# A change to a kernel

A Trainium2 kernel in Tile. Each change is traced through the code before it is run; then its result is given, and at the end why.

## The inputs

The reference program's inputs, by name, type and shape:

~~~text
x: float32 [16, 100, 256]
ctx_768: float32 [16, 361, 192]
L0_attn_w_qkvff: float32 [1280, 256]
L0_attn_w_gated: float32 [256, 256]
L0_attn_b_gated: float32 [256]
L0_attn_w_proj: float32 [256, 256]
L0_attn_b_proj: float32 [256]
L0_attn_gn_w: float32 [256]
L0_attn_gn_b: float32 [256]
L0_attn_w_ff: float32 [256, 512]
L0_attn_rms_w: float32 [256]
L0_xattn_Wq: float32 [256, 256]
L0_xattn_bq: float32 [256]
L0_xattn_Wk: float32 [192, 256]
L0_xattn_bk: float32 [256]
L0_xattn_Wv: float32 [192, 256]
L0_xattn_bv: float32 [256]
L0_xattn_Wo: float32 [256, 256]
L0_xattn_bo: float32 [256]
L0_ffn_Wg: float32 [8, 256]
L0_ffn_W1: float32 [8, 512, 256]
L0_ffn_W2: float32 [8, 512, 256]
L0_ffn_W3: float32 [8, 256, 512]
L1_attn_W_in: float32 [256, 4256]
L1_attn_conv_w: float32 [2176, 1, 4]
L1_attn_conv_b: float32 [2176]
L1_attn_A_log: float32 [32]
L1_attn_D_param: float32 [32]
L1_attn_dt_bias: float32 [32]
L1_attn_norm_w: float32 [2048]
L1_attn_W_out: float32 [2048, 256]
L1_xattn_Wq: float32 [256, 1024]
L1_xattn_Wk: float32 [192, 1024]
L1_xattn_Wv: float32 [192, 1024]
L1_xattn_Wo: float32 [1024, 256]
L1_xattn_bo: float32 [256]
L1_ffn_rhs: float32 [256, 256]
~~~

## The kernel

This version passes the check below. Parts that the changes do not touch are left out, as marked.

~~~python
from contextlib import ExitStack
import numpy as np
import concourse.bass as bass
import concourse.tile as tile
from concourse import mybir
from concourse._compat import with_exitstack
F32 = mybir.dt.float32
BF16 = mybir.dt.bfloat16
AF = mybir.ActivationFunctionType
ALU = mybir.AluOpType
AX = mybir.AxisListType
P = 128
B = 16
T = 100
C = 256
G = 4
NG = B // G
GT = G * T
CTX = 361
CC = 192
KTILES = [(0, 128), (128, 128), (256, 105)]
EPS = 1e-5
MAGIC = 12582912.0
PV = {}
_n = 0
# ... lines 26 to 28 left out
]:
    PV[_name] = (_n, _n + _w)
    _n += _w
PV_N = _n
RV = {}
_n = 0
for _name, _w in [("b_proj", 256), ("bo0", 256), ("bo1", 256), ("A_log", 32), ("dt_bias", 32)]:
# ... lines 36 to 43 stand in the diff
    ("wq", 1024), ("wk", 1024), ("wv", 512), ("ff1", 1024), ("wg", 512), ("wp", 512), ("ff2", 1024),
    ("tabq", 400), ("tabk", 400), ("fold", 128), ("decay", 1600),
    ("xq", 512), ("xk", 384), ("xv", 512), ("xo", 512),
# ... lines 47 to 54 stand in the diff
    shape[axis] = n
    return v.to_broadcast(shape)
class Net:
    def __init__(self, ctx, tc, a):
        self.tc, self.nc, self.a = tc, tc.nc, a
        pool = lambda name, bufs, **kw: ctx.enter_context(tc.tile_pool(name=name, bufs=bufs, **kw))
# ... lines 61 to 67 stand in the diff
        shape = [P, 2, 512] if tag == "sc" else [P, 512]
        return self.psum.tile(shape, F32, tag=tag, name=tag)
    def load_constants(self):
# ... lines 71 to 76 stand in the diff
            nc.sync.dma_start(x, a["x"][g * G : (g + 1) * G].rearrange("b t c -> t b c"))
            self.x.append(x)
        self.pv = const.tile([P, PV_N], F32, tag="pv", name="pv")
        nc.sync.dma_start(self.pv, a["pvec"])
        self.rv = const.tile([P, RV_N], F32, tag="rv", name="rv")
        nc.gpsimd.dma_start(self.rv, a["rvec"].to_broadcast([P, RV_N]))
        self.eps = const.tile([P, 1], F32, tag="eps", name="eps")
        nc.vector.memset(self.eps, EPS)
        self.ones = const.tile([P, P], F32, tag="ones", name="ones")
        nc.vector.memset(self.ones, 1.0)
    def c(self, name):
        lo, hi = CN[name]
        return self.cn[:, lo:hi]
    def v(self, name, i=0, rows=P):
        lo, _ = PV[name]
        return self.pv[:rows, lo + i : lo + i + 1]
    def row(self, name):
        lo, hi = RV[name]
        return self.rv[:T, lo:hi]
    def ident(self, n):
        return self.cn[:n, :n]
    def mm(self, out, pairs):
        for i, (lhsT, rhs) in enumerate(pairs):
            self.nc.tensor.matmul(out, lhsT, rhs, start=i == 0, stop=i == len(pairs) - 1)
    def transposed(self, x, out, scale=None):
        nc = self.nc
        for k in range(2):
            pt = self.ps("tr")
            for b in range(G):
                nc.tensor.transpose(
                    pt[:, b * T : (b + 1) * T], x[:, b, k * P : (k + 1) * P], self.ident(T)
                )
            if scale is None:
                nc.scalar.copy(out[:, k, :], pt[:, :GT])
            else:
                nc.vector.tensor_scalar(out[:, k, :], pt[:, :GT], self.v(scale, k), None, ALU.mult)
    def layernorm(self, r):
        nc, small = self.nc, self.small
        mv = small.tile([T, G, 2], F32, tag="ln_mv", name="ln_mv")
        for b in range(G):
            st = small.tile([T, 6], F32, tag="ln_st", name="ln_st")
            nc.vector.bn_stats(st, r[:, b, :])
            nc.vector.bn_aggr(mv[:, b, :], st)
        rstd = small.tile([T, G], F32, tag="ln_rstd", name="ln_rstd")
        nc.scalar.activation(rstd, mv[:, :, 1], AF.Sqrt, bias=self.eps[:T])
        nc.vector.reciprocal(rstd, rstd)
        for b in range(G):
            nc.vector.tensor_scalar(
                r[:, b, :], r[:, b, :], mv[:, b, 0:1], rstd[:, b : b + 1], ALU.subtract, ALU.mult
            )
    def plus_row(self, x, name):
# ... lines 128 to 139 stand in the diff
                eng.dma_start(
                    to.rearrange("p (k n) -> p k n", k=k), dram.rearrange("(k p) n -> p k n", p=rows)
                )
        put("wq", 2, a["l0_wq"], nc.sync)
        put("wk", 2, a["l0_wk"], nc.gpsimd)
        put("tabq", None, a["tabq"], nc.sync)
        put("tabk", None, a["tabk"], nc.gpsimd)
        put("fold", None, a["fold"], nc.gpsimd)
        put("wv", 2, a["l0_wv"], nc.sync)
        put("ff1", 2, a["l0_ff1"], nc.gpsimd)
        put("wg", 2, a["l0_wg"], nc.sync)
        put("decay", None, a["decay"], nc.gpsimd, rows=T)
        put("wp", 2, a["l0_wp"], nc.sync)
        put("ff2", 4, a["l0_ff2"], nc.gpsimd)
        put("xq", 2, a["x0_wq"], nc.sync)
# ... lines 155 to 167 stand in the diff
    def retention(self, pool, g):
        nc, small, x = self.nc, self.small, self.x[g]
        sq = pool.tile([T, G, C], F32, tag="tok", bufs=3, name="sq")
        nc.gpsimd.tensor_tensor(sq, x, x, ALU.mult)
        inv = small.tile([T, G], F32, tag="inv", name="inv")
        nc.vector.tensor_reduce(inv, sq, AX.X, ALU.add)
        nc.vector.tensor_scalar(inv, inv, 1.0 / C, 1e-16, ALU.mult, ALU.max)
        nc.scalar.activation(inv, inv, AF.Sqrt)
        nc.vector.reciprocal(inv, inv)
        xn = pool.tile([T, G, C], F32, tag="tok", bufs=3, name="xn")
        nc.vector.tensor_tensor(xn, x, bc(inv, 2, C), ALU.mult)
        xT = pool.tile([P, 2, GT], F32, tag="xT", bufs=3, name="xT")
        self.transposed(x, xT)
        xnT = pool.tile([P, 2, GT], F32, tag="xT", bufs=3, name="xnT")
# ... lines 182 to 184 left out
        for i in range(4):
            for name, out in (("wq", qT), ("wk", kT)):
                pq = self.ps("mm")
# ... lines 188 to 192 left out
                if name == "wq":
                    to = out[:, i, :]
                else:
                    to = pool.tile([P, GT], F32, tag="kraw", name="kraw")
# ... lines 197 to 202 left out
            pk = self.ps("tr")
            lo, hi = L0["fold"]
# ... lines 205 to 207 left out
        for h in range(2):
            pv = self.ps("mm")
            for b in range(2):
                at = (2 * h + b) * T
# ... lines 212 to 218 left out
            pf = self.ps("mm")
# ... lines 220 to 225 left out
        for i in range(2):
            pg = self.ps("mm")
# ... lines 228 to 233 left out
        for h in range(2):
            py = self.ps("mm")
            for b in range(2):
                at = (2 * h + b) * T
                for p in range(2):
                    sc = self.ps("sc")
# ... lines 240 to 286 left out
        for k in range(2):
            pt = self.ps("tr")
# ... lines 289 to 297 left out
        r = self.xp.tile([T, G, C], F32, tag="x", name="r")
        for h in range(2):
            po = self.ps("mm")
            for b in range(2):
                at = (2 * h + b) * T
                self.mm(
                    po[:T, b * C : (b + 1) * C],
                    [(ff[:, k, at : at + T], self.w("ff2", k)) for k in range(4)]
                    + [(yT[:, k, at : at + T], self.w("wp", k)) for k in range(2)],
                )
            two = slice(2 * h, 2 * h + 2)
            nc.vector.tensor_tensor(
                r[:, two, :], po[:T, :].rearrange("t (b c) -> t b c", b=2), xb[:, two, :], ALU.add
            )
        nc.gpsimd.tensor_tensor(r, r, x, ALU.add)
        self.layernorm(r)
        self.x[g] = r
# ... lines 315 to 321 stand in the diff
            queries(0)
# ... lines 323 to 328 stand in the diff
                if n < n_quads:
                    scores(b, quad)
                    if b + 1 < B:
                        ahead = prepare(b + 1, quad)
                if n >= depth:
                    behind = values(*divmod(n - depth, 4))
                for i in range(max(len(ahead), len(behind))):
                    for steps in (ahead, behind):
                        if i < len(steps):
                            steps[i]()
                if n < n_quads:
# ... lines 340 to 347 stand in the diff
        return ct
    def project(self, outs, wide, halves):
        for out, (lhsT, rhs) in zip(outs, wide):
            self.nc.tensor.matmul(out, lhsT, rhs, start=True, stop=False)
        for out, (lhsT, rhs) in zip(outs, halves):
            self.nc.tensor.matmul(out, lhsT, rhs, start=False, stop=True)
    def probs_transposed(self, probs, pT, k, evict):
        k0, n = KTILES[k]
        pt = self.ps("tr")
        for h in range(4):
            self.nc.tensor.transpose(
                pt[:n, h * T : (h + 1) * T], probs[:, h, k0 : k0 + n], self.ident(T)
            )
        evict(pT[:n, k, :], pt[:n, :GT])
    def inverse(self, pool, den, width):
        self.nc.vector.reciprocal(den, den)
        n = den.shape[1]
        wide = pool.tile([T, n, width], F32, tag="wide", name="wide")
        self.nc.gpsimd.tensor_copy(wide, bc(den, 2, width))
        return wide.rearrange("t n w -> t (n w)")
    def start_cross0(self, pool):
        nc = self.nc
        self.v0 = [
            pool.tile([P, 3, 8, 48], F32, tag=f"v{n}", bufs=1, name="v0") for n in range(2)
# ... lines 372 to 374 left out
        lo, _ = PV["bv"]
        po = self.ps("mm")
        self.mm(
            po[:T, :C],
            [(self.pv[:, lo + k : lo + k + 1].to_broadcast([P, T]), self.w("xo", k)) for k in range(2)],
        )
        lo, hi = RV["bo0"]
        nc.vector.tensor_tensor(self.rv[:T, lo:hi], po[:T, :C], self.rv[:T, lo:hi], ALU.add)
    def cross0(self, pool):
# ... lines 384 to 390 stand in the diff
            qT = pool.tile([P, 2, 2, GT], F32, tag="qT", name="qT")
            for i in range(2):
                pq = self.ps("mm")
                self.mm(
                    pq[:, :GT], [(self.w("xq", k, i * P, (i + 1) * P), xT[:, k, :]) for k in range(2)]
                )
                for e in range(2):
                    nc.vector.tensor_scalar(
                        qT[:, i, e, :], pq[:, :GT], self.v("bq", i), self.v("mask", e), ALU.add, ALU.mult
                    )
            qTs[g] = qT
        def keys(b):
            ct, kT = ctx[b], kTs[b]
            pk = [self.ps("mm") for _ in range(2)]
            self.project(
                [pk[i][:, :CTX] for i in range(2)],
                [(wk[:, i * P : (i + 1) * P], ct[:, 0, :]) for i in range(2)],
# ... lines 408 to 414 left out
        def sources(b, tiles):
            ct, v = ctx[b], self.v0[b % 2]
            pv = [self.ps("mm") for _ in tiles]
            rows = [slice(KTILES[k][0], sum(KTILES[k])) for k in tiles]
            self.project(
                [p[: KTILES[k][1], :C] for p, k in zip(pv, tiles)],
                [(ct[:, 0, at], wv[:, :C]) for at in rows],
                [
                    (ct[64 * i : 64 * i + 64, 1, at], wv[64 * i : 64 * i + 64, C:])
                    for i, at in enumerate(rows)
                ],
            )
            for p, k in zip(pv, tiles):
                n = KTILES[k][1]
                nc.scalar.copy(
# ... lines 430 to 432 left out
        def prepare(b, part):
            if part == 0:
                ctx[b] = self.load_context(pool, b)
                kTs[b] = pool.tile([P, 2, CTX], F32, tag="kT", name="kT")
                return [lambda: keys(b)]
            return [lambda: sources(b, (0, 1)), lambda: sources(b, (2,))] if part == 2 else []
        def scores(b, quad):
            if quad == 0:
# ... lines 441 to 447 stand in the diff
            for h in range(4):
                strip = slice(32 * h, 32 * h + 32)
                nc.tensor.matmul(
                    sc[h // 2][:T, h % 2, :CTX], qTs[g][strip, i, e, at : at + T], kTs[b][strip, i, :],
                    start=True, stop=True,
                )
            for h in range(4):
                nc.vector.tensor_scalar(
                    s[:, h, :], sc[h // 2][:T, h % 2, :CTX], -1e4, 1e4, ALU.max, ALU.min,
                    accum_out=top[:, h : h + 1],
                )
            nc.gpsimd.tensor_scalar(s, s, 1e4, -1e4, ALU.min, ALU.max)
        def weigh(b, quad):
            i, e = quad // 2, quad % 2
            s, top = probs[b, quad], tops.pop((b, quad))
# ... lines 463 to 468 left out
        def values(b, quad):
# ... lines 470 to 474 left out
                    pos[i] = self.ps("mm")
# ... lines 476 to 486 left out
                    ons[b] = pool.tile([P, 2, T], F32, tag="on", name="on")
# ... lines 488 to 496 left out
        def finish(b):
            g, at = b // G, b % G * T
            if b % G == 0:
                oTs[g] = pool.tile([P, 2, GT], F32, tag="oT", name="oT")
            wide = self.inverse(pool, dens.pop(b), 16)
            pt = self.ps("tr")
            for i in range(2):
                nc.tensor.transpose(
                    pt[:, i * T : (i + 1) * T], wide[:, i * P : (i + 1) * P], self.ident(T)
                )
            nc.vector.tensor_tensor(
                oTs[g][:, :, at : at + T], pt[:, : 2 * T].rearrange("p (i t) -> p i t", i=2),
                ons.pop(b), ALU.mult,
            )
            if b % G == G - 1:
# ... lines 512 to 518 stand in the diff
        for h in range(2):
            po = self.ps("mm")
            for b in range(2):
                at = (2 * h + b) * T
                self.mm(po[:T, b * C : (b + 1) * C], [(lhsT(at), rhs) for lhsT, rhs in pairs])
            two = slice(2 * h, 2 * h + 2)
            nc.vector.tensor_tensor(
# ... lines 526 to 632 stand in the diff
        pd = self.ps("mm")
        for b in range(G):
            self.mm(
                pd[:T, b * 32 : (b + 1) * 32],
                [(xT[:, k, b * T : (b + 1) * T], self.w_in[:, k, 4224:4256]) for k in range(2)],
            )
        v = tile_("dt_v")
        nc.vector.tensor_tensor(
            v, pd[:T, : 32 * G].rearrange("t (b h) -> t b h", b=G), bc(self.row("dt_bias"), 1, G), ALU.add
        )
        u, w, one, ln = tile_("dt_u"), tile_("dt_w"), tile_("dt_one"), tile_("dt_ln")
        nc.vector.scalar_tensor_tensor(u, v, -1.0, v, ALU.mult, ALU.min)
        nc.scalar.activation(u, u, AF.Exp)
        nc.vector.tensor_scalar(w, u, 1.0, None, ALU.add)
        nc.scalar.activation(ln, w, AF.Ln)
        nc.vector.tensor_scalar(one, w, 1.0, None, ALU.is_equal)
        nc.vector.scalar_tensor_tensor(w, w, -1.0, one, ALU.add, ALU.add)
        nc.vector.tensor_tensor(ln, ln, one, ALU.add)
# ... lines 651 to 659 left out
        nc.scalar.activation(acc, pc, AF.Identity, bias=bias, scale=w(3))
# ... lines 661 to 668 left out
    def mamba(self, pool, g):
        nc, small, x = self.nc, self.small, self.x[g]
        xT = pool.tile([P, 2, GT], F32, tag="xT", name="xT")
# ... lines 672 to 675 left out
        for j in range(2):
            pc = self.ps("mm")
            at = 4096 + 64 * j
            self.mm(pc[:64, :GT], [(self.w_in[:, k, at : at + 64], xT[:, k, :]) for k in range(2)])
            acc = pool.tile([64, GT], F32, tag=f"bc{j}", name="bct")
# ... lines 681 to 686 left out
        pg = self.ps("tr")
        for b in range(G):
            at = slice(b * T, (b + 1) * T)
            nc.tensor.matmul(pg[:T, at], bct[0][:, at], bct[1][:, at], start=True, stop=True)
        gm = pool.tile([T, G, T], F32, tag="gm", name="gm")
        upper, lower = self.c("upper")[:T], self.c("lower")[:T]
# ... lines 693 to 697 left out
        for block in range(4):
            xcs, szs = [], []
            for i in range(4 * block, 4 * block + 4):
                pc = self.ps("mm")
# ... lines 702 to 707 left out
                pz = self.ps("mm")
# ... lines 709 to 716 left out
            for i, xc, sz in zip(range(4 * block, 4 * block + 4), xcs, szs):
                heads = slice(2 * i, 2 * i + 2)
                pt = self.ps("tr")
# ... lines 720 to 731 left out
                for hh in range(2):
                    nc.gpsimd.tensor_tensor(
                        seg[:, :, hh, :], bc(dta[:, :, 2 * i + hh], 2, T), bc(upper, 1, G), ALU.mult
                    )
                sc = self.ps("sc")
                for j in range(2):
                    nc.tensor.matmul(
                        sc[:T, j, :GT], lower,
# ... lines 740 to 743 left out
                nc.scalar.activation(
                    m.rearrange("s (j b) h t -> s j (b h t)", j=2), sc[:T, :, :GT], AF.Exp, scale=-1.0
                )
                nc.vector.tensor_tensor(m, m, bc(gm, 2, 2), ALU.mult)
                py = self.ps("tr")
                for b in range(G):
                    for hh in range(2):
                        nc.tensor.matmul(
# ... lines 752 to 758 stand in the diff
                nc.vector.tensor_tensor(y, y, sz, ALU.mult)
                if i == 0:
                    nc.gpsimd.tensor_tensor(ssq, y, y, ALU.mult)
                else:
                    y2 = pool.tile([P, GT], F32, tag="y2", name="y2")
                    nc.gpsimd.tensor_tensor(y2, y, y, ALU.mult)
                    nc.gpsimd.tensor_tensor(ssq, ssq, y2, ALU.add)
                ys.append(y)
        pn = self.ps("tr")
        for b in range(G):
            nc.tensor.matmul(
                pn[:T, b : b + 1], ssq[:, b * T : (b + 1) * T], self.ones[:, :1], start=True, stop=True
            )
        rstd = small.tile([T, G], F32, tag="m_rstd", name="m_rstd")
        nc.scalar.activation(rstd, pn[:T, :G], AF.Sqrt, bias=self.eps[:T], scale=1.0 / 2048)
        nc.vector.reciprocal(rstd, rstd)
        r = self.xp.tile([T, G, C], F32, tag="x", name="r")
        for h in range(2):
            po = self.ps("mm")
            for b in range(2):
                at = (2 * h + b) * T
                self.mm(
                    po[:T, b * C : (b + 1) * C],
                    [(ys[i][:, at : at + T], self.w_out[:, i, :]) for i in range(16)],
                )
            for b in range(2):
                bb = 2 * h + b
                nc.vector.scalar_tensor_tensor(
                    r[:, bb, :], po[:T, b * C : (b + 1) * C], rstd[:, bb : bb + 1], x[:, bb, :],
                    ALU.mult, ALU.add,
# ... lines 789 to 801 stand in the diff
            else:
                self.x1[name] = w[:, :1536]
                nc.gpsimd.dma_start(self.x1[name], a[f"x1_{name}"])
            if n < 2:
                part = w[:, 2048:].rearrange("p (k n) -> p k n", k=4)
                nc.sync.dma_start(part, wo[:, 4 * n : 4 * n + 4, :])
                self.x1_wo += [part[:, k, :] for k in range(4)]
    def cross1(self, pool):
        nc, small = self.nc, self.small
        qTs, rs, ctx, kTs, vs, oTs, probs, dens = ({} for _ in range(8))
        wk, wv = self.x1["wk"], self.x1["wv"]
        def queries(g):
            x = self.x[g]
            xT = pool.tile([P, 2, GT], F32, tag="xT", name="xT")
            self.transposed(x, xT)
            qTs[g] = []
            for i in range(8):
                pq = self.ps("mm")
# ... lines 820 to 829 left out
            pk = [self.ps("mm") for _ in range(2)]
# ... lines 831 to 848 left out
            pv = [self.ps("mm") for _ in range(2)]
# ... lines 850 to 861 left out
        def prepare(b, part):
# ... lines 863 to 869 left out
        def scores(b, quad):
            g, at = b // G, slice(b % G * T, (b % G + 1) * T)
            top = small.tile([T, 4], F32, tag="top", name="top")
            s = pool.tile([T, 4, CTX], F32, tag="s", bufs=3, name="s")
            sc = [self.ps("sc") for _ in range(2)]
# ... lines 875 to 891 left out
        def weigh(b, quad):
# ... lines 893 to 895 left out
        def values(b, quad):
# ... lines 897 to 905 left out
                po = self.ps("tr")
# ... lines 907 to 920 left out
        def finish(b):
            g, oT = b // G, oTs.pop(b)
            po = self.ps("mm")
            self.mm(po[:T, :C], [(oT[:, k, :], self.x1_wo[k]) for k in range(8)])
            row = rs[g][:, b % G, :]
            nc.vector.tensor_tensor(row, po[:T, :C], row, ALU.add)
            if b % G == G - 1:
                self.close(rs[g], g)
        self.attend(scores, prepare, values, finish, queries, weigh, 2)
    def quantize_rhs(self, pool):
        nc, small = self.nc, self.small
# ... lines 932 to 934 left out
        nc.vector.tensor_copy(self.ident16, self.c("ident"))
        self.rhs_q = pool.tile([P, 2, C], BF16, tag="rhs_q", bufs=1, name="rhs_q")
        self.rhs_s = pool.tile([T, C], F32, tag="rhs_s", bufs=1, name="rhs_s")
        ps_s = self.ps("mm")
        for o in range(2):
            pt = self.ps("tr")
# ... lines 941 to 950 left out
            pb = self.psum.tile([P, 2, P], BF16, tag="tr", name="tr16")
# ... lines 952 to 960 left out
    def scales(self, src, rows, n):
        nc, small = self.nc, self.small
        scale = small.tile([rows, n], F32, tag="q_scale", name="q_scale")
        inv = small.tile([rows, n], F32, tag="q_inv", name="q_inv")
        nc.vector.tensor_reduce(scale, src, AX.X, ALU.max, apply_absolute_value=True)
# ... lines 966 to 968 left out
    def int8_product(self, pool, g):
# ... lines 970 to 980 left out
        for k in range(2):
            pt = self.psum.tile([P, G, T], BF16, tag="tr", name="tr16")
# ... lines 983 to 988 left out
        for h in range(2):
            po = self.ps("mm")
            for b in range(2):
                at = (2 * h + b) * T
                self.mm(
                    po[:T, b * C : (b + 1) * C],
                    [(qT[:, k, at : at + T], self.rhs_q[:, k, :]) for k in range(2)],
                )
            for b in range(2):
                bb = 2 * h + b
                nc.vector.scalar_tensor_tensor(
                    r[:, bb, :], po[:T, b * C : (b + 1) * C], scale[:, bb : bb + 1], self.rhs_s,
                    ALU.mult, ALU.mult,
                )
        nc.gpsimd.tensor_tensor(r, r, x, ALU.add)
        self.layernorm(r)
        self.x[g] = r
@with_exitstack
# ... lines 1007 to 1029 stand in the diff
            net.int8_product(pool, g)
            nc.sync.dma_start(out[g * G : (g + 1) * G].rearrange("b t c -> t b c"), net.x[g])
def _tables():
    f = np.float32
    out = {}
    consts = np.zeros((P, CN_N), f)
    consts[:, 0:128] = np.eye(P, dtype=f)
    i = np.arange(T)
# ... lines 1038 to 1043 stand in the diff
    power = np.arange(-T // 2, T - T // 2, dtype=f) / f(128)
    scale = (scale_vec[None, :] ** power[:, None]).astype(f)
    inv_freq = (f(1.0) / f(10000.0) ** (np.arange(half, dtype=f) / f(half))).astype(f)
    angle = np.arange(T, dtype=f)[:, None] * inv_freq[None, :]
    for name, sc in (("tabq", scale), ("tabk", f(1.0) / scale)):
        sin = np.repeat(np.sin(angle) * sc, 2, axis=1).T
        cos = np.repeat(np.cos(angle) * sc, 2, axis=1).T
        sin = np.where(np.arange(C)[:, None] % 2 == 0, -sin, sin)
        rows = np.stack([cos.reshape(16, 16, T), sin.reshape(16, 16, T)], axis=1)
        out[name] = np.ascontiguousarray(
            rows.reshape(4, P, T).transpose(1, 0, 2).reshape(P, 4 * T).astype(f)
        )
    r = np.arange(P)
    out["fold"] = ((r[:, None] // 32 == r[None, :] // 32) & (r[:, None] % 16 == r[None, :] % 16)).astype(f)
    gamma = f(1.0) - f(2.0) ** (f(-5.0) - np.arange(16, dtype=f))
    diff = i[None, :] - i[:, None]
    decay = gamma[:, None, None] ** np.maximum(diff, 0).astype(f)[None]
# ... lines 1061 to 1065 left out
def _columns(v, rows=P):
# ... lines 1067 to 1075 left out
def _layout(i):
# ... lines 1077 to 1080 left out
    rows = np.concatenate([h + r, h + (r ^ 1)], axis=1).reshape(-1)
# ... lines 1082 to 1119 left out
    rows = {
# ... lines 1121 to 1146 left out
~~~

## The check

Each version is built for the chip and then run in the instruction-level simulator with its race detector on. The run must end, and the outputs must be finite and agree with the reference within bounds. A version can fail by a data race, a semaphore race, a deadlock, NaN or inf, wrong values, a read of memory that it has not written, or a refusal by the build. The simulator fills memory that was never written with NaN and refuses most reads of bytes that still belong to an earlier tile. Tile gives a tile its slot at its first write; tiles of one tag take their slots in the order in which the code first writes them, while other ready work may be reordered; a deadlock over slots is found when the kernel is built. The race detector takes semaphore waits and drains, with what follows from them, as order. Queue order serves between TensorE's matmuls and transposes, except in the row-tile case below; on another engine it does not order a compute instruction's write after an earlier compute instruction's read, whatever the distance. It also counts as data races, when nothing orders them, two engines on one PSUM bank and 32-partition quadrant, reads included; two matmuls from different row tiles of one tiling mode into one bank and quadrant; and two Pool instructions in which different Q7 cores both read or both write the same 16 partitions, the cores being counted from each operand's start partition. A wait on an engine's compute instruction covers its earlier compute instructions. Most reads of SBUF or PSUM bytes last written under another tensor's name are refused, padding included.

## Change 1, to the kernel above

~~~diff
--- before.py
+++ after.py
@@ -36,8 +36,12 @@
     RV[_name] = (_n, _n + _w)
     _n += _w
 RV_N = _n
-CN = {"ident": (0, 128), "upper": (128, 228), "lower": (228, 328), "rev": (328, 336)}
-CN_N = 336
+CN = {"ident": (0, 128), "upper": (128, 228), "lower": (228, 328), "rev": (328, 336), "first": (336, 344),
+      "tile": (344, 376)}
+CN_N = 376
+N_TILES = (2 * B * T + 8 * 127) // P
+E_TILES = -(-B * T // P)
+ROWS = (7 * E_TILES + N_TILES) * P
 L0 = {}
 _n = 0
 for _name, _w in [
@@ -47,8 +51,8 @@
 ]:
     L0[_name] = (_n, _n + _w)
     _n += _w
-WA_N = 2 * 4256 + 16 * 256
-assert _n <= WA_N
+L0_N = _n
+X0 = L0["xq"][0]
 def bc(ap, axis, n):
     v = ap.unsqueeze(axis)
     shape = list(v.shape)
@@ -61,7 +65,7 @@
         self.const = pool("const", 1)
         self.xp = pool("x", 6)
         self.small = pool("small", 3)
-        self.wb = pool("wb", 3)
+        self.sent = {}
         self.psum = pool("psum", 2, space=bass.MemoryType.PSUM)
         self.load_constants()
     def ps(self, tag):
@@ -71,6 +75,10 @@
         nc, a, const = self.nc, self.a, self.const
         self.cn = const.tile([P, CN_N], F32, tag="cn", name="cn")
         nc.sync.dma_start(self.cn, a["consts"])
+        self.slots = const.tile([T, 2, B], mybir.dt.uint32, tag="slots", name="slots")
+        self.shares = const.tile([T, 2, B], F32, tag="shares", name="shares")
+        self.rank = const.tile([T, B + 1, 8], F32, tag="rank", name="rank")
+        self.rows = self.tc.dram_tile([ROWS, C], F32, name="rows")
         self.x = []
         for g in range(NG):
             x = self.xp.tile([T, G, C], F32, tag="x", name="x_in")
@@ -128,12 +136,13 @@
         out = self.xp.tile([T, G, C], F32, tag="x", name="x_row")
         self.nc.gpsimd.tensor_tensor(out, x, bc(self.row(name), 1, G), ALU.add)
         return out
-    def load_layer0(self, wa):
+    def load_layer0(self, pool, wx):
         nc, a = self.nc, self.a
-        self.w0 = wa.tile([P, WA_N], F32, tag="wa", name="w_layer0")
+        self.w0 = pool.tile([P, X0], F32, tag="w0", name="w_retention")
+        self.wx = wx.tile([P, L0_N - X0], F32, tag="wx", name="w_cross0")
         def put(name, k, dram, eng, rows=P):
             lo, hi = L0[name]
-            to = self.w0[:rows, lo:hi]
+            to = self.columns(lo, hi, rows)
             if k is None:
                 eng.dma_start(to, dram)
             else:
@@ -155,13 +164,24 @@
         put("xk", None, a["x0_wk"], nc.gpsimd)
         put("xv", None, a["x0_wv"], nc.sync)
         put("xo", 2, a["x0_wo"], nc.gpsimd)
+        nothing = pool.tile([P, 2048], F32, tag="nothing", name="nothing")
+        nc.vector.memset(nothing, 0.0)
+        flat = self.rows.rearrange("(p n) c -> p (n c)", p=P)
+        n = ROWS * C // P
+        for at in range(0, n, 2048):
+            to = min(at + 2048, n)
+            nc.gpsimd.dma_start(flat[:, at:to], nothing[:, : to - at])
         self.w_gate = self.const.tile([P, 2, 8], F32, tag="w_gate", name="w_gate")
         nc.sync.dma_start(self.w_gate, a["moe_wg"].rearrange("(k p) n -> p k n", p=P))
+    def columns(self, lo, hi, rows=P):
+        if lo < X0:
+            return self.w0[:rows, lo:hi]
+        return self.wx[:rows, lo - X0 : hi - X0]
     def w(self, name, k, lo=None, hi=None, rows=P):
         start, end = L0[name]
         n = (end - start) // {"ff2": 4}.get(name, 2)
         lo, hi = (0, n) if lo is None else (lo, hi)
-        return self.w0[:rows, start + k * n + lo : start + k * n + hi]
+        return self.columns(start + k * n + lo, start + k * n + hi, rows)
     def tab(self, name, i):
         start, _ = L0[name]
         return self.w0[:, start + i * T : start + (i + 1) * T]
@@ -315,7 +335,7 @@
     def close(self, r, g):
         self.layernorm(r)
         self.x[g] = r
-    def attend(self, scores, prepare, values, finish, queries, weigh, depth):
+    def attend(self, scores, prepare, values, finish, queries, weigh, depth, done=lambda g: []):
         n_quads = 4 * B
         engines = {mybir.EngineType.PE, mybir.EngineType.Activation, mybir.EngineType.DVE}
         with self.tc.manual_schedule(engines=engines):
@@ -323,6 +343,7 @@
             for part in range(4):
                 for step in prepare(0, part):
                     step()
+            later = {}
             for n in range(n_quads + depth):
                 b, quad = divmod(n, 4)
                 ahead, behind = [], []
@@ -340,8 +361,17 @@
                     weigh(b, quad)
                 if n < n_quads and quad == 2 and b % G == G - 1 and b + 1 < B:
                     queries(b // G + 1)
+                for step in later.pop(n, []):
+                    step()
                 if n >= depth and (n - depth) % 4 == 3:
-                    finish((n - depth) // 4)
+                    b = (n - depth) // 4
+                    finish(b)
+                    if b % G == G - 1:
+                        for i, step in enumerate(done(b // G)):
+                            later.setdefault(n + 2 * i + 2, []).append(step)
+            for n in sorted(later):
+                for step in later[n]:
+                    step()
     def load_context(self, pool, b):
         ct = pool.tile([P, 2, CTX], F32, tag="ctx", name="ctx")
         self.nc.sync.dma_start(ct, self.a["ctxT"][b])
@@ -384,7 +414,7 @@
         nc, small = self.nc, self.small
         self.start_cross0(pool)
         qTs, oTs, ctx, kTs, dens, ons, pos, probs, tops = ({} for _ in range(9))
-        wk, wv = (self.w0[:, slice(*L0[n])] for n in ("xk", "xv"))
+        wk, wv = (self.columns(*L0[n]) for n in ("xk", "xv"))
         def queries(g):
             xT = pool.tile([P, 2, GT], F32, tag="xT", bufs=1, name="xT")
             self.transposed(self.x[g], xT)
@@ -441,7 +471,8 @@
                 dens[b] = small.tile([T, 16], F32, tag="den", name="den")
             i, e = quad // 2, quad % 2
             g, at = b // G, b % G * T
-            s = pool.tile([T, 4, CTX], F32, tag="s", bufs=3, name="s")
+            at_s = (8 - 2) * 3072 + (4 * b + quad) % 3 * 4 * CTX
+            s = self.experts_w[:T, at_s : at_s + 4 * CTX].rearrange("t (h n) -> t h n", h=4)
             sc = [self.ps("sc") for _ in range(2)]
             tops[b, quad] = top = small.tile([T, 4], F32, tag="top", name="top")
             probs[b, quad] = s
@@ -512,7 +543,7 @@
                 oT = oTs[g]
                 pairs = [(lambda at, k=k: oT[:, k, at : at + T], self.w("xo", k)) for k in range(2)]
                 self.attended(self.x[g], "bo0", pairs, g)
-        self.attend(scores, prepare, values, finish, queries, weigh, 2)
+        self.attend(scores, prepare, values, finish, queries, weigh, 2, lambda g: self.route(pool, g))
     def attended(self, x, bias, pairs, g):
         nc = self.nc
         r = self.plus_row(x, bias)
@@ -526,107 +557,218 @@
                 r[:, two, :], po[:T, :].rearrange("t (b c) -> t b c", b=2), r[:, two, :], ALU.add
             )
         self.close(r, g)
-    def gates(self, pool, xT, g):
+    def route(self, pool, g):
         nc, small = self.nc, self.small
-        pg = self.ps("mm")
-        for b in range(G):
-            self.mm(
-                pg[:T, b * 8 : (b + 1) * 8],
-                [(xT[:, k, b * T : (b + 1) * T], self.w_gate[:, k, :]) for k in range(2)],
-            )
-        gt = small.tile([T, G, 8], F32, tag="gt", name="gt")
-        nc.vector.tensor_copy(gt, pg[:T, : 8 * G].rearrange("t (b e) -> t b e", b=G))
-        rev = bc(self.c("rev")[:T], 1, G)
-        tops, masks = [], []
-        for n in range(2):
-            top = small.tile([T, G], F32, tag=f"g_top{n}", name="g_top")
-            nc.vector.tensor_reduce(top, gt, AX.X, ALU.max)
-            m = small.tile([T, G, 8], F32, tag=f"g_mask{n}", name="g_mask")
-            nc.vector.tensor_tensor(m, gt, bc(top, 2, 8), ALU.is_equal)
-            nc.vector.tensor_tensor(m, m, rev, ALU.mult)
-            first = small.tile([T, G], F32, tag="g_first", name="g_first")
-            nc.vector.tensor_reduce(first, m, AX.X, ALU.max)
-            nc.vector.tensor_tensor(m, m, bc(first, 2, 8), ALU.is_equal)
-            if n == 0:
-                nc.vector.scalar_tensor_tensor(gt, m, -3e38, gt, ALU.mult, ALU.add)
-            tops.append(top)
-            masks.append(m)
-        ex = small.tile([T, G], F32, tag="g_ex", name="g_ex")
-        nc.vector.tensor_tensor(ex, tops[1], tops[0], ALU.subtract)
-        nc.scalar.activation(ex, ex, AF.Exp)
-        p0 = small.tile([T, G], F32, tag="g_p0", name="g_p0")
-        nc.vector.tensor_scalar(p0, ex, 1.0, None, ALU.add)
-        nc.vector.reciprocal(p0, p0)
-        nc.vector.tensor_tensor(ex, ex, p0, ALU.mult)
-        w = pool.tile([T, G, 8], F32, tag="gate_w", bufs=NG, name="gate_w")
-        nc.vector.tensor_tensor(w, masks[0], bc(p0, 2, 8), ALU.mult)
-        nc.vector.tensor_tensor(masks[1], masks[1], bc(ex, 2, 8), ALU.mult)
-        nc.vector.tensor_tensor(w, w, masks[1], ALU.add)
-        return w
-    def load_expert(self, e):
-        a, w = self.a, self.wb.tile([P, 3072], F32, tag="wb", name="expert")
-        w1 = w[:, :1024].rearrange("p (k n) -> p k n", k=2)
-        w2 = w[:, 1024:2048].rearrange("p (k n) -> p k n", k=2)
-        w3 = w[:, 2048:].rearrange("p (k n) -> p k n", k=4)
-        self.nc.sync.dma_start(w1, a["moe_w1"][e].rearrange("(k p) n -> p k n", p=P))
-        self.nc.gpsimd.dma_start(w2, a["moe_w2"][e].rearrange("(k p) n -> p k n", p=P))
-        self.nc.sync.dma_start(w3, a["moe_w3"][e].rearrange("(k p) n -> p k n", p=P))
-        return w1, w2, w3
+        group = slice(g * G, (g + 1) * G)
+        masks = []
+        def gates():
+            x = self.x[g]
+            xT = pool.tile([P, 2, GT], F32, tag="xT", bufs=1, name="xT")
+            self.transposed(x, xT)
+            pg = self.ps("mm")
+            for b in range(G):
+                self.mm(
+                    pg[:T, b * 8 : (b + 1) * 8],
+                    [(xT[:, k, b * T : (b + 1) * T], self.w_gate[:, k, :]) for k in range(2)],
+                )
+            gt = small.tile([T, G, 8], F32, tag="gt", name="gt")
+            nc.vector.tensor_copy(gt, pg[:T, : 8 * G].rearrange("t (b e) -> t b e", b=G))
+            rev = bc(self.c("rev")[:T], 1, G)
+            tops = []
+            for n in range(2):
+                top = small.tile([T, G], F32, tag=f"g_top{n}", name="g_top")
+                nc.vector.tensor_reduce(top, gt, AX.X, ALU.max)
+                m = small.tile([T, G, 8], F32, tag=f"g_mask{n}", name="g_mask")
+                nc.vector.tensor_tensor(m, gt, bc(top, 2, 8), ALU.is_equal)
+                nc.vector.tensor_tensor(m, m, rev, ALU.mult)
+                first = small.tile([T, G], F32, tag="g_first", name="g_first")
+                nc.vector.tensor_reduce(first, m, AX.X, ALU.max)
+                nc.vector.tensor_tensor(m, m, bc(first, 2, 8), ALU.is_equal)
+                if n == 0:
+                    nc.vector.scalar_tensor_tensor(gt, m, -3e38, gt, ALU.mult, ALU.add)
+                tops.append(top)
+                masks.append(m)
+            both = small.tile([T, G, 8], F32, tag="g_both", name="g_both")
+            nc.vector.tensor_tensor(both, masks[0], masks[1], ALU.add)
+            masks.append(both)
+            ex, p0 = self.shares[:, 1, group], self.shares[:, 0, group]
+            nc.vector.tensor_tensor(ex, tops[1], tops[0], ALU.subtract)
+            nc.scalar.activation(ex, ex, AF.Exp)
+            nc.vector.tensor_scalar(p0, ex, 1.0, None, ALU.add)
+            nc.vector.reciprocal(p0, p0)
+            nc.vector.tensor_tensor(ex, ex, p0, ALU.mult)
+        def send():
+            x, both = self.x[g], masks[2].rearrange("t b e -> t (b e)")
+            pr = self.ps("mm")
+            nc.tensor.matmul(pr[:T, : 8 * G], self.c("upper")[:T], both, start=True, stop=True)
+            nc.tensor.matmul(
+                pr[:T, 8 * G : 16 * G], self.ones[:T, :T], both, start=True, stop=True
+            )
+            rank = self.rank
+            for b in range(G):
+                nc.vector.tensor_tensor(
+                    rank[:, g * G + b + 1, :], pr[:T, 8 * (G + b) : 8 * (G + b + 1)],
+                    rank[:, g * G + b, :], ALU.add,
+                )
+            at = small.tile([T, G, 8], F32, tag="g_at", name="g_at")
+            nc.vector.tensor_tensor(
+                at, pr[:T, : 8 * G].rearrange("t (b e) -> t b e", b=G), rank[:, group, :], ALU.add
+            )
+            for n in range(2):
+                m = masks[n]
+                nc.vector.tensor_tensor(m, m, at, ALU.mult)
+                row = small.tile([T, G], F32, tag="g_row", name="g_row")
+                nc.vector.tensor_reduce(row, m, AX.X, ALU.add)
+                nc.vector.tensor_copy(self.slots[:, n, group], row)
+            for b in range(G):
+                for n in range(2):
+                    self.unordered(
+                        "sent",
+                        nc.gpsimd.indirect_dma_start(
+                            self.rows,
+                            bass.IndirectOffsetOnAxis(
+                                ap=self.slots[:, n, g * G + b : g * G + b + 1], axis=0
+                            ),
+                            x[:, b, :],
+                            None,
+                        ),
+                    )
+        if g == 0:
+            nc.vector.tensor_copy(self.rank[:, 0, :], self.c("first")[:T])
+        return [gates, send]
+    def unordered(self, what, ins):
+        for other in self.sent.setdefault(what, []):
+            self.tc.declare_no_dep(ins.ins, other.ins, reason="different rows")
+        self.sent[what].append(ins)
+    def load_experts(self, experts):
+        a = self.a
+        for e in experts:
+            w = self.experts_w[:, e * 3072 : (e + 1) * 3072]
+            for n, (name, k) in enumerate((("moe_w1", 2), ("moe_w2", 2), ("moe_w3", 4))):
+                eng = self.nc.gpsimd if n == 1 else self.nc.sync
+                eng.dma_start(
+                    w[:, n * 1024 : (n + 1) * 1024].rearrange("p (k n) -> p k n", k=k),
+                    a[name][e].rearrange("(k p) n -> p k n", p=P),
+                )
+    def tile_map(self):
+        nc, small = self.nc, self.small
+        one = lambda n, tag, dt=F32: small.tile([1, n], dt, tag=tag, bufs=1, name=tag)
+        ends, at = one(8, "t_ends"), one(8, "t_first")
+        nc.vector.tensor_tensor(ends, self.rank[:1, B, :], self.rank[:1, 0, :], ALU.subtract)
+        nc.vector.tensor_scalar(ends, ends, 1.0 / P, 127.0 / 256, ALU.mult, ALU.add)
+        nc.vector.tensor_scalar(ends, ends, MAGIC, MAGIC, ALU.add, ALU.subtract)
+        nc.vector.tensor_tensor_scan(at, self.ones[:1, :8], ends, 0.0, ALU.mult, ALU.add)
+        past = small.tile([1, N_TILES, 7], F32, tag="t_past", bufs=1, name="t_past")
+        nc.vector.tensor_tensor(
+            past, bc(self.c("tile")[:1], 2, 7), bc(at[:, :7], 1, N_TILES), ALU.is_ge
+        )
+        expert, start = one(N_TILES, "t_expert"), one(N_TILES, "t_start")
+        nc.vector.tensor_reduce(expert, past, AX.X, ALU.add)
+        nc.vector.tensor_tensor(past, past, bc(at[:, :7], 1, N_TILES), ALU.mult)
+        nc.vector.tensor_reduce(start, past, AX.X, ALU.max)
+        nc.vector.tensor_tensor(start, self.c("tile")[:1], start, ALU.subtract)
+        nc.vector.scalar_tensor_tensor(start, expert, float(E_TILES), start, ALU.mult, ALU.add)
+        nc.vector.tensor_scalar(start, start, float(P), None, ALU.mult)
+        nc.vector.tensor_scalar(expert, expert, 3072.0, None, ALU.mult)
+        I32 = mybir.dt.int32
+        rows, columns = one(N_TILES, "t_rows", I32), one(N_TILES, "t_columns", I32)
+        nc.vector.tensor_copy(rows, start)
+        nc.vector.tensor_copy(columns, expert)
+        read = lambda ap, engine, most: nc.values_load_multi_w_load_instructions(
+            ap, engines=[engine], min_val=0, max_val=most,
+            skip_runtime_bounds_check_because="the counts of all tokens bound them",
+        )[1]
+        return (
+            read(rows, mybir.EngineType.SP, ROWS - P),
+            read(columns, mybir.EngineType.PE, 7 * 3072),
+        )
     def experts(self, pool):
         nc = self.nc
-        xTs, ws, out = [], [], list(self.x)
+        rows, columns = self.tile_map()
+        x_tiles, xTs, gs = {}, {}, {}
+        def load(j):
+            x = pool.tile([P, C], F32, tag="e_x", bufs=4, name="e_x")
+            self.unordered("tiles", nc.sync.dma_start(x, self.rows[bass.ds(rows[j], P), :]))
+            x_tiles[j] = x
+        def turn(j):
+            x = x_tiles.pop(j)
+            pt = self.ps("tr")
+            for k in range(2):
+                nc.tensor.transpose(pt[:, k * P : (k + 1) * P], x[:, k * P : (k + 1) * P], self.ident(P))
+            xT = pool.tile([P, 2, P], F32, tag="e_xT", name="e_xT")
+            nc.scalar.copy(xT.rearrange("p k t -> p (k t)"), pt[:, : 2 * P])
+            xTs[j] = xT
+        def weight(j, at, n):
+            return self.experts_w[:, bass.ds(columns[j] + at, n)]
+        def hidden(j):
+            xT = xTs.pop(j)
+            ph = self.ps("sc")
+            for n in range(2):
+                self.mm(
+                    ph[:, n, :], [(xT[:, k, :], weight(j, n * 1024 + k * 512, 512)) for k in range(2)]
+                )
+            g = pool.tile([P, 512], F32, tag="e_g", name="e_g")
+            nc.scalar.activation(g, ph[:, 0, :], AF.Silu)
+            nc.vector.tensor_tensor(g, g, ph[:, 1, :], ALU.mult)
+            gs[j] = g
+        def result(j):
+            g = gs.pop(j)
+            pt = self.ps("tr")
+            for k in range(4):
+                nc.tensor.transpose(pt[:, k * P : (k + 1) * P], g[:, k * P : (k + 1) * P], self.ident(P))
+            gT = pool.tile([P, 4, P], F32, tag="e_gT", name="e_gT")
+            nc.vector.tensor_copy(gT.rearrange("p k t -> p (k t)"), pt)
+            py = self.ps("mm")
+            self.mm(py[:, :C], [(gT[:, k, :], weight(j, 2048 + k * C, C)) for k in range(4)])
+            y = pool.tile([P, C], F32, tag="e_y", name="e_y")
+            nc.scalar.copy(y, py[:, :C])
+            self.unordered("tiles", nc.sync.dma_start(self.rows[bass.ds(rows[j], P), :], y))
+        for j in range(3):
+            load(j)
+        with self.tc.manual_schedule(engines={mybir.EngineType.PE}):
+            turn(0)
+            for j in range(N_TILES + 1):
+                if j < N_TILES:
+                    hidden(j)
+                    if j + 3 < N_TILES:
+                        load(j + 3)
+                    if j + 1 < N_TILES:
+                        turn(j + 1)
+                if j:
+                    result(j - 1)
+    def gather(self, pool):
+        nc = self.nc
         for g in range(NG):
-            xT = pool.tile([P, 2, GT], F32, tag="moe_xT", bufs=NG, name="moe_xT")
-            self.transposed(self.x[g], xT)
-            xTs.append(xT)
-            ws.append(self.gates(pool, xT, g))
-        for e in range(8):
-            w1, w2, w3 = self.experts_w[e] if e < len(self.experts_w) else self.load_expert(e)
-            for g in range(NG):
-                h = pool.tile([P, 4, GT], F32, tag="moe_h", name="moe_h")
-                for i in range(4):
-                    ph = self.ps("sc")
-                    for j, wj in enumerate((w1, w2)):
-                        self.mm(
-                            ph[:, j, :GT],
-                            [(wj[:, k, i * P : (i + 1) * P], xTs[g][:, k, :]) for k in range(2)],
-                        )
-                    nc.scalar.activation(h[:, i, :], ph[:, 0, :GT], AF.Silu)
-                    nc.vector.tensor_tensor(h[:, i, :], h[:, i, :], ph[:, 1, :GT], ALU.mult)
-                acc = out[g]
-                if e == 0:
-                    acc = self.xp.tile([T, G, C], F32, tag="x", name="moe_acc")
-                for half in range(2):
-                    py = self.ps("mm")
-                    for b in range(2):
-                        at = (2 * half + b) * T
-                        self.mm(
-                            py[:T, b * C : (b + 1) * C],
-                            [(h[:, k, at : at + T], w3[:, k, :]) for k in range(4)],
-                        )
-                    for b in range(2):
-                        bb = 2 * half + b
-                        nc.vector.scalar_tensor_tensor(
-                            acc[:, bb, :], py[:T, b * C : (b + 1) * C], ws[g][:, bb, e : e + 1],
-                            out[g][:, bb, :], ALU.mult, ALU.add,
-                        )
-                out[g] = acc
-        for g in range(NG):
-            self.layernorm(out[g])
-            self.x[g] = out[g]
-    def load_mamba(self, wa):
+            x = self.x[g]
+            r = self.xp.tile([T, G, C], F32, tag="x", name="moe_r")
+            for b in range(G):
+                bb = g * G + b
+                for n in range(2):
+                    y = pool.tile([T, C], F32, tag="e_sum", bufs=6, name="e_sum")
+                    nc.gpsimd.indirect_dma_start(
+                        y, None, self.rows,
+                        bass.IndirectOffsetOnAxis(ap=self.slots[:, n, bb : bb + 1], axis=0),
+                    )
+                    nc.vector.scalar_tensor_tensor(
+                        r[:, b, :], y, self.shares[:, n, bb : bb + 1], r[:, b, :] if n else x[:, b, :],
+                        ALU.mult, ALU.add,
+                    )
+            self.layernorm(r)
+            self.x[g] = r
+    def load_mamba(self, pool):
         nc, a = self.nc, self.a
-        w = wa.tile([P, WA_N], F32, tag="wa", name="w_mamba")
-        self.w_in = w[:, : 2 * 4256].rearrange("p (k n) -> p k n", k=2)
-        self.w_out = w[:, 2 * 4256 :].rearrange("p (k n) -> p k n", k=16)
+        self.w_in = pool.tile([P, 2, 4256], F32, tag="w_in", name="w_mamba_in")
         w_in = a["m_w_in"].rearrange("(k p) n -> p k n", p=P)
         for lo, hi, eng in ((4096, 4256, nc.sync), (2048, 4096, nc.gpsimd), (0, 2048, nc.sync)):
             eng.dma_start(self.w_in[:, :, lo:hi], w_in[:, :, lo:hi])
+        self.exp_a = self.const.tile([T, 32], F32, tag="exp_a", name="exp_a")
+        nc.scalar.activation(self.exp_a, self.row("A_log"), AF.Exp)
+    def load_mamba_out(self, pool):
+        nc, a = self.nc, self.a
+        self.w_out = pool.tile([P, 16, C], F32, tag="w_out", name="w_mamba_out")
         nc.gpsimd.dma_start(self.w_out, a["m_w_out"].rearrange("(k p) n -> p k n", p=P))
         lo, hi = PV["norm_w"]
         nc.gpsimd.tensor_tensor(self.w_out, self.w_out, bc(self.pv[:, lo:hi], 2, C), ALU.mult)
-        self.exp_a = self.const.tile([T, 32], F32, tag="exp_a", name="exp_a")
-        nc.scalar.activation(self.exp_a, self.row("A_log"), AF.Exp)
     def time_steps(self, pool, xT):
         nc = self.nc
         tile_ = lambda tag, bufs=1: pool.tile([T, G, 32], F32, tag=tag, name=tag, bufs=bufs)
@@ -752,7 +894,7 @@
                             py[64 * hh : 64 * hh + 64, b * T : (b + 1) * T],
                             xdt[:, b, hh, :], m[:, b, hh, :], start=True, stop=True,
                         )
-                y = pool.tile([P, GT], F32, tag="y", bufs=18, name="y")
+                y = pool.tile([P, GT], F32, tag="y", bufs=16, name="y")
                 nc.vector.scalar_tensor_tensor(
                     y, xc, self.v("D", i), py[:, :GT], ALU.mult, ALU.add
                 )
@@ -789,13 +931,13 @@
                 )
         self.layernorm(r)
         self.x[g] = r
-    def load_cross1(self):
+    def load_cross1(self, pool):
         nc, a = self.nc, self.a
         wo = a["x1_wo"].rearrange("(k p) n -> p k n", p=P)
         self.x1 = {}
         self.x1_wo = []
         for n, name in enumerate(("wq", "wk", "wv")):
-            w = self.wb.tile([P, 3072], F32, tag="wb", name=f"x1_{name}")
+            w = pool.tile([P, 3072], F32, tag=f"x1_{name}", name=f"x1_{name}")
             if name == "wq":
                 self.x1[name] = w[:, :2048].rearrange("p (k n) -> p k n", k=2)
                 nc.gpsimd.dma_start(self.x1[name], a["x1_wq"].rearrange("(k p) n -> p k n", p=P))
@@ -1007,23 +1149,34 @@
 def tile_decoder(ctx: ExitStack, tc: tile.TileContext, a: dict, out: bass.AP):
     nc = tc.nc
     net = Net(ctx, tc, a)
-    with tc.tile_pool(name="wa", bufs=1) as wa:
-        net.load_layer0(wa)
-        net.experts_w = [net.load_expert(e) for e in range(3)]
-        with tc.tile_pool(name="retention", bufs=2) as pool:
+    with tc.tile_pool(name="wx", bufs=1) as wx:
+        with tc.tile_pool(name="w0", bufs=1) as wp, tc.tile_pool(name="retention", bufs=2) as pool:
+            net.load_layer0(wp, wx)
             for g in range(NG):
                 net.retention(pool, g)
+        w_experts = tc.alloc_tile_pool(name="w_experts", bufs=1, side="right")
+        net.experts_w = w_experts.tile([P, 8 * 3072], F32, tag="w", name="w_experts")
+        net.load_experts(range(6))
         with tc.tile_pool(name="cross0", bufs=2) as pool:
             net.cross0(pool)
-        net.load_mamba(wa)
-        with tc.tile_pool(name="experts", bufs=2) as pool:
-            net.experts(pool)
-        net.load_cross1()
-        with tc.tile_pool(name="mamba", bufs=2) as pool:
-            for g in range(NG):
-                net.mamba(pool, g)
-    with tc.tile_pool(name="cross1", bufs=2) as pool:
-        net.cross1(pool)
+    net.load_experts(range(6, 8))
+    w_in = tc.alloc_tile_pool(name="w_in", bufs=1)
+    net.load_mamba(w_in)
+    with tc.tile_pool(name="experts", bufs=2) as pool:
+        net.experts(pool)
+    w_experts.release()
+    with tc.tile_pool(name="w_x1", bufs=1, side="right") as wp:
+        with tc.tile_pool(name="w_out", bufs=1) as w_out:
+            net.load_mamba_out(w_out)
+            net.load_cross1(wp)
+            with tc.tile_pool(name="gather", bufs=1) as pool:
+                net.gather(pool)
+            with tc.tile_pool(name="mamba", bufs=2) as pool:
+                for g in range(NG):
+                    net.mamba(pool, g)
+        w_in.release()
+        with tc.tile_pool(name="cross1", bufs=2) as pool:
+            net.cross1(pool)
     with tc.tile_pool(name="int8", bufs=2) as pool:
         net.quantize_rhs(pool)
         for g in range(NG):
@@ -1038,6 +1191,8 @@
     consts[:T, 128:228] = i[:, None] <= i[None, :]
     consts[:T, 228:328] = i[None, :] < i[:, None]
     consts[:, 328:336] = np.arange(8, 0, -1)
+    consts[:, 336:344] = np.arange(8) * (E_TILES * P) - 1
+    consts[:, 344:376] = np.arange(N_TILES)
     out["consts"] = consts
     half = C // 2
     scale_vec = (np.arange(0, C, 2, dtype=f) + f(0.4 * C)) / f(1.4 * C)
~~~

### Trace

1. Hunks in order.
   - Constants: `CN` gains `first` (336:344) and `tile` (344:376), and `N_TILES`, `E_TILES`, `ROWS` appear.
   - `WA_N` gives way to `L0_N` and `X0`.
   - Pool `wb` goes; `sent`, `slots`, `shares`, `rank` and a DRAM tile `rows` come.
   - Layer 0 weights split into `w0` and `wx`; `nothing` zeroes `rows`.
   - `attend` gains `done` and `later`.
   - Cross0's `s` becomes a window of `experts_w`.
   - `gates` becomes `route`; `tile_map`, sparse `experts` and `gather` are new.
   - Mamba loads split; `y` drops to 16 buffers; `load_cross1` takes a pool.
   - Driver pools gain left and right sides.
   - `_tables` fills two constants.

2. Constants. `N_TILES = (3200 + 1016) // 128` = 32, the width of `tile`. `E_TILES` = ceil(1600/128) = 13. `ROWS` = (91 + 32) * 128 = 15744. `first` is e*1664 - 1 on all rows. `CN_N` = 376 matches the last slice.

3. Weight split. Entries before `xq` sum to 1024+1024+512+1024+512+512+1024+400+400+128+1600 = 8160 = `X0`. The four x entries add 1920, the width of `wx`. No entry straddles, so `columns` picks one tile by `lo < X0`. `w("xo", 1)` gives offsets inside `wx`. Pool `wx` outlives cross0. The two `tab` tables stay in `w0`, used by retention only. This closes.

4. Zeroing. `n` = 15744*256/128 = 31488; `at` = 0, 2048, ..., 30720, the last piece 768 wide. All of `rows` is written, from a tile that `nc.vector.memset(nothing, 0.0)` fills. Padding rows read later are therefore zeros, not NaN.

5. `later`. For b = 3, finish happens at n = 17; gates goes to 19 and send to 21. Middle, b = 7: n = 33, steps at 35 and 37. Last, b = 15: n = 65, steps 67 and 69, outside the 66 trips, so the closing loop over `sorted(later)` runs them. `finish(b)` runs before `done`, so `self.x[g]` is already the attended value. `route(pool, 0)` copies `first` into `rank[:, 0]` before any send.

6. Could the in-order PE, ACT and DVE streams starve on PSUM tag `mm`? `pos[i]` is taken in `values`; its hold appears to be one quad pair (lines 470 to 486 are partly left out). Gates comes at n = 19, after values of n = 17, which is quad 1; a pair ends there. Send comes at n = 21 after values of quad 3. Each asks for one `mm` tile and evicts it itself. Even one held accumulator leaves a slot. `xT` with bufs=1: `queries(1)` at n = 14, gates at 19, `queries(2)` at 30; each is consumed in its own call. No cycle is found.

7. Rank arithmetic. `upper` is i <= j, so its matmul gives the inclusive count down the token partitions; the ones matmul gives totals in columns 32:64. `rank[b+1] = total + rank[b]`. The slot is e*1664 - 1 + inclusive count, first slot e*1664. Masks are 0/1 after `is_equal`, so mask times `at` summed over e selects one slot. Largest slot 7*1664 + 1599 = 13247, exact in fp32. The two starting matmuls share a bank with disjoint columns; the Trainium skill's PSUM page says `first_mm` clears bits, not data, and neither group accumulates afterwards. Mask tags have 3 buffers and are first reused by the next group, after send.

8. `s` windows. Start 18432, stride 1444, three windows, end 18432 + 4332 = 22764, below 24576. `load_experts(range(6))` ends at 18432, so it does not touch them. Window (4b+quad)%3 at n repeats that of n-3, whose values ran in trip n-1; the tile's access history orders the new write after those reads. Experts 6 and 7 load over the windows after cross0, under the same tensor name, and cover all 6144 columns and all 128 partitions. A foreign-name read does not arise.

9. `tile_map`. Count c gives round(c/128 + 127/256): c=0 → 0.496 → 0; c=1 → 0.504 → 1; c=128 → 1.496 → 1; c=129 → 1.504 → 2. The scan with ones and `ends` is a running sum. `past` over seven ends gives expert 0 to 7; the maximum of past*end gives the first tile. The total is at most floor(4216/128) = 32 tiles. With counts 1600, 1600 and zeros: expert 0 has tiles 0..12, expert 1 has 13..25, tiles 26..31 go to expert 7 at rows (91 + 0..5)*128, zeros. Worst row block is 91 + 31 = 122, times 128 = 15616 = `ROWS - P`. The column maximum 7*3072 + 2048 + 3*256 + 256 = 24576 ends exactly at the tile. In bounds.

10. Are dropped dependencies safe? `unordered("sent", ...)`: slots of distinct (token, expert) pairs are distinct, as the two masks name different experts. `unordered("tiles", ...)` drops load against store. Across j the row blocks are distinct, since no expert below 7 exceeds 13 tiles. Load j and store j share rows, but store j needs `y`, from `gT`, from `g`, from `xT`, from load j, so data waits order them. Load against scatter, scatter against zeroing, and gather against stores sit in different lists or in none, so no `declare_no_dep` names those pairs. Whether the history keeps every one of the 32 unordered stores for the later gather is builder behaviour the printed lines do not show.

11. Expert loop. `turn(0)`, `hidden(0)`, `load(3)`, `turn(1)`; j = 16: `hidden(16)`, `load(19)`, `turn(17)`, `result(15)`; last, j = 32: `result(31)`. At `load(j+3)` the tiles j+1, j+2, j+3 are live, within four slots. PSUM: each `mm` call writes one bank, 512 or 256 fp32; `sc` has two banks, one per `n`. `weight(...)` is a moving operand with a register offset on PE, and `columns` is loaded for PE, `rows` for SP, which issues both DMAs. Thirty-two registers on each engine are held; the Trainium skill does not give a register limit.

12. Gather. `r[:, b, :]` is first written from `x`, then accumulated at n = 1. Shares are 1/(1+ex) and ex/(1+ex), as before. `x` has four live tiles plus `r` in six slots. Indirect DMAs go on gpsimd, which the skill's DMA page names for indirect patterns.

13. Space. Mamba phase: before 36864 + 50432 = 87296; after 36864 + 34048 + 16384 = 87296, with `y` saving 3200. Constants grow 160+128+128+544 = 960; small grows about 384+384+96+1472 = 2336, less the removed `g_ex` and `g_p0`. Net is about level. Cross0: 98304 + 7680 - 17328 = 88656 against 87296, up 1360 plus those constants; its total cannot be formed. Experts: 98304 + 34048 + 16384 = 148736 plus x 24576 and a few KiB of constants, under 208 KiB. Pool order: left side closes `w_out` before `w_in.release()`, right side releases `w_experts` before `w_x1`. Nested correctly.

14. `y` with 16 buffers: `ys` holds exactly 16 in one group, all read by the projection before the next group's first `y`. The next group waits only on earlier code. Closes.

15. Weighing. No certain fault was found. The riskiest access is the `rows` traffic with dependencies dropped; it is closed by disjoint slots and by the chain ending in the store of `y`. What remains is register count and dependency bookkeeping, both unseen. The version is expected to pass.

Verdict before the run: it passes the check (chance of passing: 70 in 100).

### Result

The version passed the check. It also gave the right result on a Trainium2 chip.

## Why change 1 passed

A near version was refused by the build:

~~~text
ValueError: declare_no_dep: I-6855 -> I-6827 (reason: different rows) is not allowed: it is a manual_schedule() region's issue order on SP
  line 1300, in kernel: nc = build({k: (v.shape, v.dtype) for k, v in a.items()})
  line 1294, in build: with tile.TileContext(nc) as tc:
~~~

From that version to this one:

~~~diff
--- before.py
+++ after.py
@@ -79,6 +79,5 @@
         self.shares = const.tile([T, 2, B], F32, tag="shares", name="shares")
         self.rank = const.tile([T, B + 1, 8], F32, tag="rank", name="rank")
-        self.rows_in = self.tc.dram_tile([ROWS, C], F32, name="rows_in")
-        self.rows_out = self.tc.dram_tile([ROWS, C], F32, name="rows_out")
+        self.rows = self.tc.dram_tile([ROWS, C], F32, name="rows")
         self.x = []
         for g in range(NG):
@@ -168,5 +167,5 @@
         nothing = pool.tile([P, 2048], F32, tag="nothing", name="nothing")
         nc.vector.memset(nothing, 0.0)
-        flat = self.rows_in.rearrange("(p n) c -> p (n c)", p=P)
+        flat = self.rows.rearrange("(p n) c -> p (n c)", p=P)
         n = ROWS * C // P
         for at in range(0, n, 2048):
@@ -627,5 +626,5 @@
                         "sent",
                         nc.gpsimd.indirect_dma_start(
-                            self.rows_in,
+                            self.rows,
                             bass.IndirectOffsetOnAxis(
                                 ap=self.slots[:, n, g * G + b : g * G + b + 1], axis=0
@@ -690,5 +689,5 @@
         def load(j):
             x = pool.tile([P, C], F32, tag="e_x", bufs=4, name="e_x")
-            nc.sync.dma_start(x, self.rows_in[bass.ds(rows[j], P), :])
+            self.unordered("tiles", nc.sync.dma_start(x, self.rows[bass.ds(rows[j], P), :]))
             x_tiles[j] = x
         def turn(j):
@@ -724,8 +723,8 @@
             y = pool.tile([P, C], F32, tag="e_y", name="e_y")
             nc.scalar.copy(y, py[:, :C])
-            self.unordered("stored", nc.sync.dma_start(self.rows_out[bass.ds(rows[j], P), :], y))
+            self.unordered("tiles", nc.sync.dma_start(self.rows[bass.ds(rows[j], P), :], y))
         for j in range(3):
             load(j)
-        with self.tc.manual_schedule(engines={mybir.EngineType.PE, mybir.EngineType.SP}):
+        with self.tc.manual_schedule(engines={mybir.EngineType.PE}):
             turn(0)
             for j in range(N_TILES + 1):
@@ -748,5 +747,5 @@
                     y = pool.tile([T, C], F32, tag="e_sum", bufs=6, name="e_sum")
                     nc.gpsimd.indirect_dma_start(
-                        y, None, self.rows_out,
+                        y, None, self.rows,
                         bass.IndirectOffsetOnAxis(ap=self.slots[:, n, bb : bb + 1], axis=0),
                     )
~~~

The place where it could most easily have broken is `declare_no_dep` meeting an order that Tile must keep. The near version had `manual_schedule(engines={mybir.EngineType.PE, mybir.EngineType.SP})` and passed each store on `nc.sync` through `self.unordered("stored", ...)`. Its only other list, `"sent"`, holds `nc.gpsimd` DMAs. The refused pair on SP is therefore two stores.

The deciding rule comes from the message: a dependency that is a manual region's issue order on an engine may not be declared away. Here the region reads `engines={mybir.EngineType.PE}`, so the `"tiles"` DMAs on SP have no manual order to contradict. The `"sent"` scatters run inside the region of `attend`, whose engines are PE, Activation and DVE; Pool is not among them.

The one buffer `rows` needs its own argument. Different tiles use different row blocks: 1600 tokens give at most 13 tiles per expert, the stride `E_TILES`; the tiles left over go to expert 7, the last, and `ROWS` leaves room for them. Load j and store j share rows, but the store's `y` derives from that load, and data dependencies carry the order. The near run says nothing about this part, since it was refused at the build.

The trace in hindsight. The forecast was right. Step 10 closed the row overlaps; no step set the `unordered` calls against the engines of either manual region, the point the near version failed on. Step 6, "values of n = 17, which is quad 1", holds for quad index 17, whose `values(4, 1)` runs in trip 19; trip 17 itself runs `values(3, 3)`. Step 7, "first reused by the next group": with 3 buffers a mask slot is first reused by the fourth group, g = 3. Step 6 rested on left-out lines; steps 10 and 11 left store bookkeeping and register count open. The pass settles the register count for this version, along with the space left unsummed; of the store bookkeeping it shows only that this run gave no race report.

To carry over. When a change declares DMAs independent, list the engine that issues each one and check that no enclosing `manual_schedule` names that engine; then show that the accesses touch different rows or are linked through data.
